# A change to a kernel

A Trainium2 kernel in raw Bass. Each change is traced through the code before it is run; then its result is given, and at the end why.

## The inputs

The reference program's inputs, by name, type and shape:

~~~text
L0_attn_x: float32 [8, 512, 128]
L0_attn_w_norm: float32 [128]
L0_attn_W_in: float32 [128, 96]
L0_attn_b_in: float32 [96]
L0_attn_W_x: float32 [32, 32]
L0_attn_b_x: float32 [32]
L0_attn_W_dt: float32 [32, 32]
L0_attn_b_dt: float32 [32]
L0_attn_W_out: float32 [32, 128]
L0_attn_b_out: float32 [128]
L0_ffn_W_r: float32 [128, 128]
L0_ffn_W_k: float32 [128, 128]
L0_ffn_W_v: float32 [128, 128]
L0_ffn_mu_r: float32 [128]
L0_ffn_mu_k: float32 [128]
L1_attn_f_in_proj: float32 [512, 128]
L1_attn_f_conv_w: float32 [256, 1, 4]
L1_attn_f_conv_b: float32 [256]
L1_attn_f_x_proj: float32 [96, 256]
L1_attn_f_dt_w: float32 [256, 64]
L1_attn_f_dt_b: float32 [256]
L1_attn_f_A_log: float32 [256, 16]
L1_attn_f_D: float32 [256]
L1_attn_f_out_proj: float32 [128, 256]
L1_attn_b_in_proj: float32 [512, 128]
L1_attn_b_conv_w: float32 [256, 1, 4]
L1_attn_b_conv_b: float32 [256]
L1_attn_b_x_proj: float32 [96, 256]
L1_attn_b_dt_w: float32 [256, 64]
L1_attn_b_dt_b: float32 [256]
L1_attn_b_A_log: float32 [256, 16]
L1_attn_b_D: float32 [256]
L1_attn_b_out_proj: float32 [128, 256]
L1_attn_ln_g: float32 [128]
L1_attn_ln_b: float32 [128]
L1_ffn_Wg: float32 [128, 8]
L1_ffn_We: float32 [128, 128]
L1_ffn_be: float32 [128]
L2_attn_Wq: float32 [128, 128]
L2_attn_Wkv: float32 [256, 128]
L2_attn_Wo: float32 [128, 128]
L2_ffn_Wr: float32 [128, 16]
L2_ffn_Wg: float32 [16, 128, 64]
L2_ffn_Wu: float32 [16, 128, 64]
L2_ffn_Wd: float32 [16, 64, 128]
L2_ffn_Sg: float32 [128, 128]
L2_ffn_Su: float32 [128, 128]
L2_ffn_Sd: float32 [128, 128]
L3_attn_Wqkv: float32 [384, 128]
L3_attn_bqkv: float32 [384]
L3_attn_Wo: float32 [128, 128]
L3_attn_bo: float32 [128]
L3_attn_wq: float32 [8]
L3_attn_wk: float32 [8]
L3_ffn_gate_W: float32 [128, 8]
L3_ffn_gate_b: float32 [8]
L3_ffn_expert_W: float32 [8, 128, 128]
L3_ffn_expert_b: float32 [8, 128]
~~~

## The kernel

This version passes the check below. Parts that the changes do not touch are left out, as marked.

~~~python
from contextlib import ExitStack
import numpy as np
import concourse.bass as bass
from concourse import mybir
F32 = mybir.dt.float32
BF16 = mybir.dt.bfloat16
ALU = mybir.AluOpType
ACT = mybir.ActivationFunctionType
AX = mybir.AxisListType
B, T, D = 8, 512, 128
NT = T // 128
PAD = 3
H, DH = 16, 8
NS, DR = 16, 64
NEG = -1e30
GROUPS = [
    [("cen", 128, 128), ("cenh", 128, 128), ("avg", 128, 128), ("ident", 128, 128), ("rev8", 128, 8), ("rev16", 128, 16),
     ("wr", 128, 128), ("wk", 128, 128), ("wv", 128, 128), ("mur", 128, 1), ("muk", 128, 1)],
    [("win", 128, 96), ("wn", 128, 1), ("bin", 32, 3), ("wx", 32, 32), ("bx", 32, 1), ("wdt", 32, 32),
     ("bdt", 32, 1), ("wout", 32, 128), ("bout", 128, 1),
     ("l1g", 128, 8), ("l1e", 128, 128), ("l1b", 128, 1)],
    [(p + n, r, c) for p in ("mf_", "mb_") for n, r, c in
# ... lines 23 to 31 left out
PASSING = ["ones", "upper", "mq", "mt"]
COLS = {}
EDGE = [0]
# ... lines 35 to 41 left out
WIDTH = EDGE[-1]
ORDER = {
# ... lines 44 to 157 left out
def numbered(text, *keys):
    return " ".join(text.replace("#", k) for k in keys)
LN = {"pe": "cen avg", "act": "sq ln rs", "dve": "h"}
LN1 = {"pe": "cen avg", "act": "hc sq ln rs", "dve": "h"}
def chain(pe="", act="", dve="", pool="", ln=LN):
    mine = {"pe": pe, "act": act, "dve": dve, "pool": pool}
    return {e: (ln.get(e, "") + " " + mine[e]).split() for e in mine}
ROUTER = "mx d v m mask sums rec "
KINDS = {
# ... lines 167 to 187 left out
    def __init__(self, strand, kind, b):
        self.strand, self.kind, self.b, self.of = strand, kind, b, {}
        for e, names in KINDS[kind].items():
            for n in names:
                assert (n, e) not in self.of
                strand.total[e] += 1
                self[n, e] = strand.total[e]
        self.after = []
    def pe(self, n):
        return self.strand.pe, self[n, "pe"]
    def act(self, n):
        return self.strand.act, self[n, "act"]
    def dve(self, n):
        return self.strand.dve, self[n, "dve"]
    def pool(self, n):
        return self.strand.pool, self[n, "pool"]
class Strand:
    def __init__(self, sem, name):
        self.name = name
        self.pe, self.act, self.dve, self.pool = (sem(name + "_" + e) for e in ("pe", "act", "dve", "pool"))
        self.total = {"pe": 0, "act": 0, "dve": 0, "pool": 0}
        self.sent = {"pe": 0, "act": 0, "dve": 0, "pool": 0}
    def given(self, e, sem, j, n):
        self.sent[e] += 1
        assert self.sent[e] == j[n, e], (j.kind, e, n)
        return sem, 1
    def by_pe(self, j, n):
        return self.given("pe", self.pe, j, n)
    def by_act(self, j, n):
        return self.given("act", self.act, j, n)
    def by_dve(self, j, n):
        return self.given("dve", self.dve, j, n)
    def by_pool(self, j, n):
        return self.given("pool", self.pool, j, n)
def weave(order, strands):
    at = 0
    while at < len(order):
        name, end = order[at], at + 1
        while end < len(order) and order[end].isdigit():
            end += 1
        for _ in range(int(order[at + 1:end])):
            next(strands[name])
        at = end
    for name in strands:
        for _ in strands[name]:
            pass
def build(nc, xin, wts, cst, out):
    with ExitStack() as ctx:
        def sb(name, shape, dt=F32):
            return ctx.enter_context(nc.sbuf_tensor(name, shape, dt))
        def sem(name):
            return ctx.enter_context(nc.semaphore(name))
        W = sb("W", [128, WIDTH])
        def w(name, lo=0, hi=None):
            at, rows, cols = COLS[name]
            return W[0:rows, at + lo:at + (cols if hi is None else hi)]
        NX = 6
        tX = [sb(f"X{b}", [128, T])[:, :] for b in range(NX)]
        X = [tX[b % NX] for b in range(B)]
        psum = [ctx.enter_context(nc.psum_tensor(f"ps{i}", [128, 512], F32)) for i in range(5)]
        PL, PM, PS = (p[:, :] for p in psum[0:3])
        PF = [p[:, :] for p in psum[3:5]]
        PR, PO = (ctx.enter_context(nc.psum_tensor(f"ps{i}", [128, m, 512], F32)) for i, m in ((5, 2), (7, 1)))
        PA = [PR[:, 0, :], PR[:, 1, :], PO[:, 0, :]]
        eps = sb("eps", [128, 5])
        e5, e8, e6, one, half = (eps[:, i:i + 1] for i in range(5))
# ... lines 254 to 256 left out
        identb, upb, oneb, mqb, mtb = (sb(n, [128, 128], BF16) for n in ("identb", "upb", "oneb", "mqb", "mtb"))
# ... lines 258 to 264 left out
        rows = {p: nc.dram_tensor("rows" + p, (32, T), F32, kind="Internal").ap() for p in "fb"}
        NB, NBB, NH = 3, 2, 3
# ... lines 267 to 269 left out
        NG = 3
        tF = [sb(f"tF{i}", [128, T]) for i in range(NG)]
        NC = 3
        cr = [sb(f"cr{i}", [128, T]) for i in range(NC)]
        shares = nc.dram_tensor("shares", (16, T), F32, kind="Internal").ap()
        hN, rN = sb("hN", [128, T]), sb("rN", [128, T])
        NP = 2
# ... lines 277 to 282 left out
        parts = [[nc.dram_tensor(f"parts{i}{k}", (3, 128, T), BF16, kind="Internal").ap() for k in range(2)] for i in range(2)]
        class Small:
            def __init__(self, n, m):
                self.d, self.e, self.v, self.mask = (sb(f"{n}{i}", [128, NT, m]) for i in ("d", "e", "v", "mask"))
                if m == 16:
                    self.mask2, self.v2 = sb(n + "mask2", [128, NT, m]), sb(n + "v2", [128, NT, m])
                self.s = sb(n + "s", [128, 8, NT])
                self.mk = sb(n + "mk", [128, NT, 8], BF16)
        smL, smF = Small("smL", 8), Small("smF", 16)
        def row(t, n):
            return t[:, n, :]
        def over(ap, n):
            return ap.unsqueeze(2).broadcast_to([128, NT, n])
        L, M, F, A, X_ = (Strand(sem, n) for n in "LMFAX")
# ... lines 297 to 300 left out
        s_bs, s_cs = [sem(f"s_bs{i}") for i in range(NB)], [sem(f"s_cs{i}") for i in range(NB)]
        s_a, s_h, s_y, s_yp, s_bp, s_cp, s_cv = (sem("s_" + n) for n in ("a", "h", "y", "yp", "bp", "cp", "cv"))
        s_cr, s_shares = [sem(f"s_cr{i}") for i in range(NC)], sem("s_shares")
        s_dq, s_dk, s_bo = (sem(n) for n in ("s_dq", "s_dk", "s_bo"))
        s_qs, s_ks, s_nm = ([sem(f"{n}{g}") for g in range(2)] for n in ("s_qs", "s_ks", "s_nm"))
        s_mx, s_red, s_sc, s_ex, s_pv, s_strip = (sem("s_" + n) for n in ("mx", "red", "sc", "ex", "pv", "strip"))
        SET = {n: i + 1 for i, n in enumerate(
            ("eps", "om", "wr2", "wk2", "l0", "identb", "carry", "cst", "win", "mw", "am", "g", "bo"))}
        STEPS = range(-1, B + 3)
# ... lines 310 to 357 left out
        EXPERTS = [j for j in jf.values() if j.kind != "l1"]
        NTH = {id(j): i for i, j in enumerate(EXPERTS)}
        def load_of(j, i):
            return 8 * NTH[id(j)] + i - 1
        def share_free(n):
            return EXPERTS[n // 8].pool(f"w{n % 8 + 1}")
        ATT = {(b, int(n == "a3")): i for i, (b, n) in enumerate(ja)}
        BATCHES = range(B)
        SEQ = [(k, p, s) for k in BATCHES for p in "fb" for s in range(NS)]
        EARLY = 3 * NS
        def c_dve(n):
            return n < EARLY or n % 2 == 1
        def times_b_done(n, g=1):
            return s_bp, 2 * n + 1 + g
        def times_c_done(n):
            mine = sum(c_dve(m) == c_dve(n) for m in range(n + 1))
            return (s_cv, mine) if c_dve(n) else (s_cp, 2 * mine)
        def added(n):
            return s_y, n // NS + 1 if n < EARLY else EARLY // NS + n - EARLY + 1
        def state_free(n):
            return (s_yp, n + 1) if n < EARLY else added(n)
        def tops(l3):
            if l3:
                return [([(i, qt, a, 0)], T) for i in range(8) for qt in range(NT) for a in range(2)]
            out = []
            for i in range(0, 8, 4):
                for qt, k in ((0, 4), (1, 2), (2, 1), (3, 1)):
                    nk = 128 * (qt + 1)
                    out += [([(f + d, qt, a, d * nk) for d in range(k)], nk) for f in range(i, i + 4, k) for a in range(2)]
            return out
        def weights(l3):
            tiles = [[(kt, 0, T)] for kt in range(NT)] if l3 else [[(0, 0, T)], [(1, 0, 384)], [(2, 0, 256), (3, 256, 128)]]
            return [(g, p, t) for g in range(2) for p in range(4) for t in tiles]
        FIRST = 8
        TOPS, UNITS = [tops(0), tops(1)], [weights(0), weights(1)]
        KINDS_A = [int(n == "a3") for _, n in ja]
        def bank_of(u):
            return u % 2 if u < FIRST else (2, 0, 1)[(u - FIRST) % 3]
        def last_in_bank(u):
            return max((v for v in range(u) if bank_of(v) == bank_of(u)), default=None)
        def tops_of(n):
            return sum(len(TOPS[l]) for l in KINDS_A[:n])
        def units_of(n, pair=0):
            return sum(len(UNITS[l]) for l in KINDS_A[:n]) + (pair * len(UNITS[KINDS_A[n]]) // 8 if pair else 0)
        def tensor_engine(eng):
            def mm(o, l, r, start=True, stop=True, skip_group_check=False):
                return eng.matmul(o, l, r, start=start, stop=stop, skip_group_check=skip_group_check)
            def ln(j, x, A, Bk, r, cen="cen"):
                k = j.strand
                for s, v in j.after:
                    eng.wait_ge(s, v)
                mm(A, w(cen), x).then_inc(*k.by_pe(j, "cen"))
                yield
                eng.wait_ge(*j.act("sq"))
                mm(Bk, w("avg"), r[:, :]).then_inc(*k.by_pe(j, "avg"))
                yield
            def ln1(j, x, P, r, cen="cen"):
                k = j.strand
                for s, v in j.after:
                    eng.wait_ge(s, v)
                mm(P, w(cen), x).then_inc(*k.by_pe(j, "cen"))
                yield
                eng.wait_ge(*j.act("sq"))
                mm(P, w("avg"), r[:, :]).then_inc(*k.by_pe(j, "avg"))
                yield
            def ffn0(j):
# ... lines 424 to 426 left out
                mm(PL, wk1, hc, stop=False)
                mm(PL, wk2[:, :], hp, start=False).then_inc(*L.by_pe(j, "K"))
                yield
                eng.wait_ge(*j.act("relu"))
                mm(PL, wr1, hc, stop=False)
                mm(PL, wr2[:, :], hp, start=False).then_inc(*L.by_pe(j, "R"))
                yield
                eng.wait_ge(*j.act("sig"))
# ... lines 435 to 452 left out
            def logits(j, o, h, wr, n):
                for i in range(NT):
                    last = mm(o[:, i * n:(i + 1) * n], h[:, i * 128:(i + 1) * 128], w(wr))
                last.then_inc(*j.strand.by_pe(j, "lg"))
# ... lines 457 to 482 left out
            def lnm(j):
                if j.b == 0:
                    eng.wait_ge(s_w[2], 16)
                yield from ln1(j, X[j.b], PM, rM)
# ... lines 487 to 524 left out
            def fin(j):
                eng.wait_ge(*j.dve("sum"))
                yield from ln1(j, y1["f"], PM, rM, "cenh")
            def transpose_shares(j, n, o):
                eng.wait_ge(*j.dve("c"))
                for i in range(NT):
                    last = mm(o[0:n, i * 128:(i + 1) * 128], smF.e[:, i, 0:n], w("ident"))
                last.then_inc(*F.by_pe(j, "T"))
            def ffn2(j):
                O, W = PF
# ... lines 535 to 541 left out
                def gate(u):
                    if u == 0 and j.b == 0:
                        eng.wait_ge(s_set, SET["g"])
                    if u:
                        eng.wait_ge(*j.dve(f"pr{u - 1}"))
                    mm(W, w("l2g", 128 * u - 128, 128 * u) if u else w("sg"), hF[:, :]).then_inc(*F.by_pe(j, f"G{u}"))
                def up(u):
                    eng.wait_ge(*j.dve(f"sl{u}"))
                    mm(W, w("l2u", 128 * u - 128, 128 * u) if u else w("su"), hF[:, :]).then_inc(*F.by_pe(j, f"U{u}"))
                def down(u):
                    eng.wait_ge(*(j.pool(f"w{u}") if u else j.dve("pr0")))
                    mm(O, w("l2d", 128 * u - 128, 128 * u) if u else w("sd"), tF[u % NG][:, :], start=u == 0,
                       stop=u == 8).then_inc(*F.by_pe(j, f"D{u}"))
                gate(0)
# ... lines 556 to 576 left out
            def ffn3(j):
                O, W = PF
# ... lines 579 to 586 left out
                eng.wait_ge(*j.act("cr"))
                mm(O, w("l3b"), rF[0:8, :], start=True, stop=False).then_inc(*F.by_pe(j, "bias"))
                yield
                for i in range(1, 9):
                    eng.wait_ge(*j.pool(f"w{i}"))
                    mm(O, w("l3w", 128 * i - 128, 128 * i), tF[i % NG][:, :], start=False, stop=i == 8).then_inc(
                        *F.by_pe(j, f"D{i}"))
                    yield
# ... lines 595 to 618 left out
            def maxima(j, l3, before):
                n = ATT[j.b, l3]
                for u, (pieces, nk) in enumerate(TOPS[l3]):
                    if pieces[0][0] % 4 == 0 and pieces[0][1:3] == (0, 0):
                        eng.wait_ge(s_qs[pieces[0][0] // 4], 192 * (n + 1))
                        eng.wait_ge(s_ks[pieces[0][0] // 4], 192 * (n + 1))
                    if last_in_bank(u) is not None:
                        eng.wait_ge(s_red, tops_of(n) + last_in_bank(u) + 1)
                    elif n:
                        eng.wait_ge(*(before.dve("x") if bank_of(u) == 2 else (s_ex, 2 * units_of(n))))
                    elif bank_of(u) < 2:
                        eng.wait_ge(*added(EARLY - 1))
                    o, k = PA[bank_of(u)], len(pieces)
                    for i, qt, a, c in pieces:
                        t = mm(o[:, c:c + nk], Qs[64 * a:64 * a + 48, i, 128 * qt:128 * qt + 128], Ks[64 * a:64 * a + 48, i, 0:nk],
                               start=c == 0, skip_group_check=True)
                    if not l3:
                        to = o[:, 0:k * nk].rearrange("p (k c) -> p k c", k=k)[:, :, nk - 128:nk]
                        t = mm(to, identb[:, :], mqb[:, :].unsqueeze(1).broadcast_to([128, k, 128]), start=False,
                               skip_group_check=True)
                    t.then_inc(s_mx, 1)
                    yield
                eng.wait_ge(*j.dve("n3"))
                o, cb = PA[0][0:48, 0:256].bitcast(BF16), cbN[:, :, :, :].rearrange("p t k e -> p (t k e)")
                for i in range(NT):
                    t = eng.transpose(o[:, i * 128:(i + 1) * 128], cb[:, i * 48:(i + 1) * 48], identb[:, :])
                t.then_inc(*X_.by_pe(j, "T"))
                yield
            def attention(j, l3):
                n, name = ATT[j.b, l3], "a3" if l3 else "a2"
                O = PA[2]
                def scores(e, a):
                    g, p, tiles = UNITS[l3][e]
                    i, m = 4 * g + p, units_of(n) + e
                    if 2 * e % len(UNITS[l3]) == 0:
                        eng.wait_ge(s_nm[g], 32 * (n + 1))
                    if e:
                        eng.wait_ge(s_ex, 2 * m - 1 + a)
                    for kt, c, nq in tiles:
                        t = mm(PA[a][:, c:c + nq], Ks[64 * a:64 * a + 51, i, 128 * kt:128 * kt + 128],
                               Qs[64 * a:64 * a + 51, i, T - nq:T], start=c == 0, skip_group_check=True)
                    if l3:
                        t.then_inc(s_sc, 1)
                def mask(e, a):
                    if not l3:
                        k = len(UNITS[l3][e][2])
                        to = PA[a][:, 0:256 * k].rearrange("p (k c) -> p k c", k=k)[:, :, 0:128]
                        mm(to, identb[:, :], mtb[:, :].unsqueeze(1).broadcast_to([128, k, 128]), start=False,
                           skip_group_check=True).then_inc(s_sc, 1)
                def values(e):
                    g, p, tiles = UNITS[l3][e]
                    m, per = units_of(n) + e, len(UNITS[l3]) // 2
                    eng.wait_ge(s_strip, 16 * n + 8 * g + 2 * p + 2)
                    eng.wait_ge(s_ex, 2 * (m + 1))
                    if e == 0 and n:
                        eng.wait_ge(*j.after[-1])
                    if e == per:
                        eng.wait_ge(*j.dve("on0"))
                    for kt, c, nq in tiles:
                        for a in range(2):
                            t = mm(O[64 * a:64 * a + 64, T - nq:T], strips[2 * (p % 2) + a][:, kt, 24 - 8 * p:88 - 8 * p],
                                   tN[m % NP][:, a, c:c + nq], start=e % per == 0, stop=e % per == per - 1 and kt == NT - 1,
                                   skip_group_check=True)
                    t.then_inc(s_pv, 1)
                for e in range(len(UNITS[l3])):
                    scores(e, 0)
                    scores(e, 1)
                    mask(e, 0)
                    mask(e, 1)
                    yield
                    if e:
                        values(e - 1)
                        yield
                values(len(UNITS[l3]) - 1)
                yield
                eng.wait_ge(*j.dve("on1"))
                if j.b == 0:
                    eng.wait_ge(s_w[5 if l3 else 4], 16)
                if l3 and j.b == 0:
                    mm(O[:, 0:1], w("a3o"), w("a3bv")).then_inc(s_bo, 1)
                    yield
# ... lines 700 to 715 left out
            def strand_m():
                for (b, n), j in jm.items():
                    if n in ("mf", "mb"):
                        yield from pre(j, n[1])
                    elif n in ("pf", "pb"):
                        yield from post(j, n[1])
                    else:
                        yield from (lnm if n == "ln" else fin)(j)
            def strand_s():
                for n, (k, p, s) in enumerate(SEQ[:EARLY]):
                    if n and s == 0:
                        eng.wait_ge(*added(n - 1))
                    eng.wait_ge(*times_c_done(n))
                    for g in range(2):
                        last = mm(PA[g], w("ident"), rh[n % NH][:, g, :], start=s == 0, stop=s == NS - 1)
                    last.then_inc(s_yp, 1)
                    yield
            def strand_f():
                for (b, n), j in jf.items():
                    if n == "l1":
                        yield from l1(j, PF[1], PF[0], hF[:, :], smF, ln(j, X[b], PF[1], PF[0], rF))
                    else:
                        yield from (ffn2 if n in ("f0", "f1") else ffn3)(j)
            def strand_x():
                before = None
                for (b, n), j in jx.items():
                    yield from maxima(j, int(n == "a3"), before)
                    before = ja[b, n]
            def strand_a():
                for (b, n), j in ja.items():
                    yield from attention(j, int(n == "a3"))
            weave(ORDER["pe"], {"L": strand_l(), "M": strand_m(), "S": strand_s(), "F": strand_f(), "X": strand_x(), "A": strand_a()})
        def vector_engine(eng):
            tt, ts, stt = eng.tensor_tensor, eng.tensor_scalar, eng.scalar_tensor_tensor
            red, cp = eng.tensor_reduce, eng.tensor_copy
            def setup():
# ... lines 752 to 764 left out
                eng.memset(hA[:, 0:PAD], 0.0).then_inc(s_set, 1)
                cp(identb[:, :], w("ident")).then_inc(s_set, 1)
                for i in range(2):
                    last = eng.memset(carry[i][0][:, :], 0.0)
                last.then_inc(s_set, 1)
                eng.wait_ge(s_cst, 16)
                for i, to in enumerate((oneb, upb, mqb, mtb)):
                    last = cp(to[:, :], rh[0][:, 0, 128 * i:128 * i + 128])
                last.then_inc(s_set, 1)
                eng.wait_ge(s_w[1], 16)
# ... lines 775 to 778 left out
            def setup_later():
                eng.wait_ge(s_w[2], 16)
                for p in "fb":
                    for c in (w(f"m{p}_cw"), w(f"m{p}_cb")):
                        ts(c, c, 0.5, None, ALU.mult)
                    last = ts(w(f"m{p}_in", 256, 512), w(f"m{p}_in", 256, 512), 0.5, None, ALU.mult)
                last.then_inc(s_set, 1)
                eng.wait_ge(s_seta, 1)
                ts(Am[:, :], Am[:, :], -1.0, None, ALU.mult).then_inc(s_set, 1)
            def ln(j, o, A, r):
                eng.wait_ge(*j.act("rs"))
                tt(o, A, r[:, :], ALU.mult).then_inc(*j.strand.by_dve(j, "h"))
                yield
            def ln1(j, o, P):
                eng.wait_ge(*j.act("rs"))
                tt(o, o, P, ALU.mult).then_inc(*j.strand.by_dve(j, "h"))
                yield
            def ffn0(j):
                yield from ln1(j, hA[:, PAD:], PL)
                eng.wait_ge(*j.pe("V"))
                stt(tL[:, 0, :], tL[:, 0, :], 1.0, PL, ALU.add, ALU.mult).then_inc(*L.by_dve(j, "rv"))
                yield
# ... lines 801 to 819 left out
            def pick(j, sm, n, rev, scores, first, names):
# ... lines 821 to 834 left out
                eng.wait_ge(*j.dve(m))
                out = (sm.mask if first else sm.mask2)[:, :, 0:n]
                tt(out, vv, over(mx, n), ALU.is_equal).then_inc(*k.by_dve(j, mask))
            def router(j, sm, o, n, rev, floor=None):
                k = j.strand
                l3 = o[:, 0:NT * n].rearrange("p (t e) -> p t e", e=n)
                d, e = sm.d[:, :, 0:n], sm.e[:, :, 0:n]
                eng.wait_ge(*j.pe("lg"))
                if floor is not None:
                    tt(d, l3, w("l3gb").unsqueeze(1).broadcast_to([128, NT, n]), ALU.add).then_inc(*k.by_dve(j, "gb"))
                    eng.wait_ge(*j.dve("gb"))
                    ts(d, d, floor, None, ALU.max).then_inc(*k.by_dve(j, "floor"))
# ... lines 847 to 851 left out
                eng.wait_ge(*j.dve("d"))
                pick(j, sm, n, rev, d, True, (None, "v", "m", "mask"))
                yield
                eng.wait_ge(*j.act("ex"))
# ... lines 856 to 859 left out
            def l1(j, A, Bk, sm, y, which, norm):
                k = j.strand
                yield from norm
                yield from router(j, sm, A, 8, "rev8")
                mask = sm.mask[:, :, 0:8]
                eng.wait_ge(*j.dve("mask"))
                cp(sm.mk[:, :, :], mask).then_inc(*k.by_dve(j, "mk"))
                yield
                old, new, loc = carry[which][j.b % 2], carry[which][(j.b + 1) % 2], sm.v[:, :, 0:8]
                eng.wait_ge(*j.pe("C"))
                tt(loc, Bk[:, 0:32].rearrange("p (t e) -> p t e", e=8),
                   old[:, :].unsqueeze(1).broadcast_to([128, NT, 8]), ALU.add).then_inc(*k.by_dve(j, "loc"))
                tt(new[:, :], Bk[:, 32:40], old[:, :], ALU.add).then_inc(*k.by_dve(j, "new"))
                eng.wait_ge(*j.dve("loc"))
                stt(loc, loc, 512.0, mask, ALU.is_le, ALU.mult).then_inc(*k.by_dve(j, "keep"))
                eng.wait_ge(*j.dve("keep"))
                red(row(sm.s, 4), loc, AX.X, ALU.add).then_inc(*k.by_dve(j, "gate"))
# ... lines 877 to 885 left out
            def lnm(j):
                yield from ln1(j, hM[j.b % 2][:, :], PM)
# ... lines 888 to 903 left out
            def post(j, p):
                for m in range(2):
                    eng.wait_ge(*j.act(f"z{m}"))
                    stt(dt[p][:, m, :], dt[p][:, m, :], 1.0, PM, ALU.add, ALU.mult).then_inc(*M.by_dve(j, f"zs{m}"))
                    yield
# ... lines 909 to 922 left out
            def top_two(j, sm, n, rev):
                e, mask, mask2, e2 = (x[:, :, 0:n] for x in (sm.e, sm.mask, sm.mask2, sm.d))
                stt(e2, mask, -2.0, e, ALU.mult, ALU.add).then_inc(*F.by_dve(j, "e2"))
                eng.wait_ge(*j.dve("e2"))
                pick(j, sm, n, rev, e2, False, ("eq2", "v2", "m2", "mask2"))
                eng.wait_ge(*j.dve("mask2"))
                tt(mask, mask, mask2, ALU.add).then_inc(*F.by_dve(j, "both"))
                eng.wait_ge(*j.dve("both"))
            def ffn2(j):
                O, W = PF
                if (j.b, j) == (0, jf[0, "f0"]):
                    eng.wait_ge(s_w[3], 16)
                    ts(w("l2g"), w("l2g"), 0.5, None, ALU.mult)
                    eng.wait_ge(s_w[4], 16)
                    ts(w("sg"), w("sg"), 0.5, None, ALU.mult).then_inc(s_set, 1)
                yield from ln(j, hF[:, :], W, rF)
                yield from router(j, smF, O, 16, "rev16")
                e, mask = smF.e[:, :, :], smF.mask[:, :, :]
                eng.wait_ge(*j.dve("mask"))
                top_two(j, smF, 16, "rev16")
                yield
                stt(e, e, 0.5, mask, ALU.mult, ALU.mult).then_inc(*F.by_dve(j, "half"))
                eng.wait_ge(*j.dve("half"))
                tt(e, e, over(row(smF.s, 2), 16), ALU.mult).then_inc(*F.by_dve(j, "c"))
                eng.wait_ge(*j.dve("c"))
                yield
                for u in range(9):
                    g = tF[u % NG][:, :]
                    eng.wait_ge(*j.act(f"si{u}"))
                    stt(g, g, 1.0, W, ALU.add, ALU.mult).then_inc(*F.by_dve(j, f"sl{u}"))
                    yield
                    eng.wait_ge(*j.dve(f"sl{u}"))
                    eng.wait_ge(*j.pe(f"U{u}"))
                    if u:
                        tt(g, g, W, ALU.mult).then_inc(*F.by_dve(j, f"pr{u}"))
                    else:
                        stt(g, g, 0.5, W, ALU.mult, ALU.mult).then_inc(*F.by_dve(j, "pr0"))
                    yield
                eng.wait_ge(*j.pe("D8"))
                tt(X[j.b], X[j.b], O, ALU.add).then_inc(*F.by_dve(j, "x"))
                yield
            def ffn3(j):
                O, W = PF
                yield from ln(j, hF[:, :], W, rF)
                yield from router(j, smF, W, 8, "rev8", 1e-4)
                e, mask = smF.e[:, :, 0:8], smF.mask[:, :, 0:8]
                eng.wait_ge(*j.dve("rec"))
                tt(e, e, over(row(smF.s, 2), 8), ALU.mult).then_inc(*F.by_dve(j, "p"))
                eng.wait_ge(*j.dve("p"))
                top_two(j, smF, 8, "rev8")
                yield
                stt(e, e, 0.1, mask, ALU.max, ALU.mult).then_inc(*F.by_dve(j, "top"))
                eng.wait_ge(*j.dve("top"))
                red(row(smF.s, 5), e, AX.X, ALU.add).then_inc(*F.by_dve(j, "tot"))
                eng.wait_ge(*j.dve("tot"))
                eng.reciprocal(row(smF.s, 7), row(smF.s, 5)).then_inc(*F.by_dve(j, "rt"))
                eng.wait_ge(*j.dve("rt"))
                stt(e, e, 0.25, over(row(smF.s, 7), 8), ALU.mult, ALU.mult).then_inc(*F.by_dve(j, "c"))
                eng.wait_ge(*j.dve("c"))
                yield
                eng.wait_ge(*j.pe("D8"))
                tt(X[j.b], X[j.b], O, ALU.add).then_inc(*F.by_dve(j, "x"))
                yield
            def prep(j, l3):
                n = ATT[j.b, l3]
                yield from ln1(j, hA[:, PAD:], PL)
                qk = (("q", tL[:, 0, :], tL[:, 2, :], spl[0]), ("k", tL[:, 1, :], tL[:, 3, :], spl[1]))
                if l3:
                    for c, q, r, sp in qk:
                        eng.wait_ge(*j.act("rs" + c))
                        stt(q, q, w("a3w" + c), r, ALU.mult, ALU.mult).then_inc(*L.by_dve(j, "n" + c))
# ... lines 994 to 1001 left out
            def maxima(j, l3):
                n = ATT[j.b, l3]
                for u, (pieces, nk) in enumerate(TOPS[l3]):
                    (i, qt, a, _), k, o = pieces[0], len(pieces), PA[bank_of(u)]
                    eng.wait_ge(s_mx, tops_of(n) + u + 1)
                    red(nmx[:, 4 * qt + 2 * (i // 4) + a, i % 4:i % 4 + k], o[:, 0:k * nk].rearrange("p (k c) -> p k c", k=k), AX.X,
                        ALU.max, negate=True).then_inc(s_red, 1)
                    yield
                eng.wait_ge(s_red, tops_of(n + 1))
# ... lines 1011 to 1019 left out
                eng.wait_ge(*j.pe("T"))
                cp(cTN[:, :], PA[0][0:48, 0:256].bitcast(BF16)).then_inc(*X_.by_dve(j, "ct"))
                yield
            def attention(j, l3):
                O = PA[2]
# ... lines 1025 to 1040 left out
            def strand_l():
                for (b, n), j in jl.items():
                    if n == "l1":
                        yield from l1(j, PL, PL, smL, tL[:, 0, :], 0, ln1(j, hA[:, PAD:], PL))
                    elif n in ("p2", "p3"):
                        yield from prep(j, int(n == "p3"))
                    else:
                        yield from (att0 if n == "at" else ffn0)(j)
            def strand_m():
                for (b, n), j in jm.items():
                    if n in ("mf", "mb"):
                        if (b, n) == (0, "mf"):
                            setup_later()
                            yield
                        yield from pre(j, n[1])
                    elif n in ("pf", "pb"):
                        yield from post(j, n[1])
                    else:
                        yield from (lnm if n == "ln" else fin)(j)
            def strand_s():
                def add_state(n):
                    k, p, s = SEQ[n]
                    eng.wait_ge(*times_c_done(n))
                    if s:
                        eng.wait_ge(*added(n - 1))
                    else:
                        eng.wait_ge(*jm[k, "m" + p].act("yi1"))
                    tt(xi[p][:, :, :], xi[p][:, :, :], rh[n % NH][:, :, :], ALU.add).then_inc(s_y, 1)
                def add_sum(n):
                    k, p, s = SEQ[n]
                    eng.wait_ge(s_yp, n + 1)
                    eng.wait_ge(*jm[k, "m" + p].act("yi1"))
                    tt(xi[p][:, :, :], xi[p][:, :, :], PR[:, :, :], ALU.add).then_inc(s_y, 1)
                for n, (k, p, s) in enumerate(SEQ):
                    for g in range(2):
                        eng.wait_ge(*times_b_done(n, g))
                        if n >= NH:
                            eng.wait_ge(*state_free(n - NH))
                        eng.wait_ge(s_a, 2 * n + g + 1)
                        eng.tensor_tensor_scan(rh[n % NH][:, g, :], PS, rb[n % NBB][:, g, :], 0.0, ALU.mult,
                                               ALU.add).then_inc(s_h, 1)
                        yield
                    if c_dve(n):
                        eng.wait_ge(s_cs[n % NB], 16 * (n // NB + 1))
                        eng.wait_ge(s_h, 2 * n + 2)
                        tt(rh[n % NH][:, :, :], rh[n % NH][:, :, :],
                           cs[n % NB][:, :].unsqueeze(1).broadcast_to([128, 2, T]), ALU.mult).then_inc(s_cv, 1)
                        yield
                    if n < EARLY:
                        if s == NS - 1:
                            add_sum(n)
                            yield
                    else:
                        if s >= 1:
                            add_state(n - 1)
                            yield
                        if s == NS - 1:
                            add_state(n)
                            yield
            def strand_f():
                for (b, n), j in jf.items():
                    if n == "l1":
                        yield from l1(j, PF[1], PF[0], smF, tF[0][:, :], 1, ln(j, hF[:, :], PF[1], rF))
                    else:
                        yield from (ffn2 if n in ("f0", "f1") else ffn3)(j)
            def strand_x():
                for (b, n), j in jx.items():
                    yield from maxima(j, int(n == "a3"))
            def strand_a():
                for (b, n), j in ja.items():
                    yield from attention(j, int(n == "a3"))
# ... lines 1112 to 1114 left out
        def scalar_engine(eng):
            act, table = eng.activation, [None]
            LE, EO = "natural_log_exp_and_others", "exp_and_others"
            def use(*names):
                if table[0] not in names:
                    table[0] = names[0]
                    eng.preload_act_table_set(names[0])
            def ln(j, A, Bk, r, e):
                k = j.strand
                eng.wait_ge(*j.pe("cen"))
                act(r[:, :], A, ACT.Square).then_inc(*k.by_act(j, "sq"))
                yield
                yield from root(j, Bk, r[:, :], e, "avg", "ln", "rs")
            def root(j, Bk, r, e, avg, ln_, rs):
                k = j.strand
                use(LE)
                eng.wait_ge(*j.pe(avg))
                act(r, Bk, ACT.Ln, bias=e).then_inc(*k.by_act(j, ln_))
                yield
                use(EO, LE)
                eng.wait_ge(*j.act(ln_))
                act(r, r, ACT.Exp, scale=-0.5).then_inc(*k.by_act(j, rs))
                yield
            def ln1(j, P, h, r):
                k = j.strand
                eng.wait_ge(*j.pe("cen"))
                act(h, P, ACT.Copy).then_inc(*k.by_act(j, "hc"))
                yield
                act(r[:, :], P, ACT.Square).then_inc(*k.by_act(j, "sq"))
                yield
                yield from root(j, P, P, e5, "avg", "ln", "rs")
# ... lines 1146 to 1158 left out
            def att0(j):
                A = Bk = PL
# ... lines 1161 to 1180 left out
                eng.wait_ge(*j.act("dt"))
                act(a, z, ACT.Identity, bias=half[0:32, :], scale=-0.5).then_inc(*L.by_act(j, "na"))
                yield
            def l1(j, Bk, sm, y, norm):
                k = j.strand
                yield from norm
                eng.wait_ge(*j.pe("Y"))
                act(y, Bk, ACT.Identity, bias=w("l1b")).then_inc(*k.by_act(j, "y"))
                yield
                use(EO, LE)
                eng.wait_ge(*j.dve("d"))
                act(sm.e[:, :, 0:8], sm.d[:, :, 0:8], ACT.Exp).then_inc(*k.by_act(j, "ex"))
                yield
            def lnm(j):
                yield from ln1(j, PM, hM[j.b % 2][:, :], rM)
                eng.wait_ge(*j.dve("h"))
                act(rev[j.b % 2][:, :], hM[j.b % 2][:, ::-1], ACT.Copy).then_inc(*M.by_act(j, "rev"))
                yield
            def pre(j, p):
# ... lines 1200 to 1230 left out
                for g in range(2):
                    act(xi[p][:, g, :], xi[p][:, g, :], ACT.Copy, scale=w(f"m{p}_dd", g, g + 1)).then_inc(
                        *M.by_act(j, f"yi{g}"))
                    yield
            def post(j, p, to):
                eng.wait_ge(s_a, 64 * j.b + (32 if p == "f" else 64))
                for m in range(2):
                    use(EO)
                    eng.wait_ge(*j.pe(f"z{m}"))
                    act(dt[p][:, m, :], PM, ACT.Tanh).then_inc(*M.by_act(j, f"z{m}"))
                    yield
                use(EO)
                eng.wait_ge(*j.pe("o"))
                act(to, PM, ACT.Tanh, scale=0.5).then_inc(*M.by_act(j, "sg"))
                yield
            def take_shares(j, o, n):
                eng.wait_ge(*j.pe("T"))
                act(rF[0:n, :], o[0:n, :], ACT.Copy).then_inc(*F.by_act(j, "cr"))
            def ffn2(j):
                yield from ln(j, PF[1], PF[0], rF, e5)
                def silu(u):
                    use(EO)
                    eng.wait_ge(*j.pe(f"G{u}"))
                    if u >= NG:
                        eng.wait_ge(*j.pe(f"D{u - NG}"))
                    act(tF[u % NG][:, :], PF[1], ACT.Tanh).then_inc(*F.by_act(j, f"si{u}"))
                use(EO, LE)
                eng.wait_ge(*j.dve("d"))
# ... lines 1259 to 1266 left out
            def ffn3(j):
                yield from ln(j, PF[1], PF[0], rF, e5)
                use(EO, LE)
                eng.wait_ge(*j.dve("d"))
                act(smF.e[:, :, 0:8], smF.d[:, :, 0:8], ACT.Exp).then_inc(*F.by_act(j, "ex"))
                yield
                take_shares(j, PF[1], 8)
                yield
# ... lines 1275 to 1306 left out
            def attention(j, l3):
                n = ATT[j.b, l3]
                R0, R1, O = PA
                for e, (g, p, tiles) in enumerate(UNITS[l3]):
                    m, nq = units_of(n) + e, sum(t[2] for t in tiles)
                    use(EO, LE)
                    for a in range(2):
                        eng.wait_ge(s_sc, 2 * m + a + 1)
                        if m >= NP:
                            eng.wait_ge(s_pv, m - NP + 1)
                        act(tN[m % NP][:, a, 0:nq], PA[a][:, 0:nq], ACT.Exp).then_inc(s_ex, 1)
                        yield
                    if 2 * (e + 1) % len(UNITS[l3]) == 0:
                        eps_ = {0: 0.0, 1: 0.0} if l3 else {0: eps[32:64, 1:2], 1: eps[96:128, 1:2]}
                        use(LE)
# ... lines 1322 to 1329 left out
            def strand_l():
                eng.wait_ge(s_set, SET["eps"])
                for (b, n), j in jl.items():
                    if (b, n) == (0, "at"):
                        eng.wait_ge(s_set, SET["win"])
                    if n == "l1":
                        yield from l1(j, PL, smL, tL[:, 0, :], ln1(j, PL, hA[:, PAD:], rL))
                    elif n in ("p2", "p3"):
                        yield from prep(j, int(n == "p3"))
                    else:
                        yield from (att0 if n == "at" else ffn0)(j)
# ... lines 1341 to 1356 left out
            def strand_s():
                for n, (k, p, s) in enumerate(SEQ):
                    if s == 0:
                        eng.wait_ge(*jm[k, "m" + p].dve("dt1"))
                    if n == 0:
                        eng.wait_ge(s_set, SET["am"])
                    for g in range(2):
                        use(EO, LE)
                        if n or g:
                            eng.wait_ge(s_h, 2 * n + g)
                        at = 32 * "fb".index(p) + 16 * g + s
                        act(PS, dt[p][:, g, :], ACT.Exp, scale=Am[:, at:at + 1]).then_inc(s_a, 1)
                        yield
            def strand_f():
                for (b, n), j in jf.items():
                    if n == "l1":
                        yield from l1(j, PF[0], smF, tF[0][:, :], ln(j, PF[1], PF[0], rF, e5))
                    else:
                        yield from (ffn2 if n in ("f0", "f1") else ffn3)(j)
            def strand_a():
                for (b, n), j in ja.items():
                    yield from attention(j, int(n == "a3"))
            weave(ORDER["act"], {"L": strand_l(), "M": strand_m(), "S": strand_s(), "F": strand_f(), "A": strand_a()})
        def pool_engine(eng):
            tt = eng.tensor_tensor
            def strand_l():
                for (b, n), j in jl.items():
                    if n in ("f0", "at", "f1"):
                        eng.wait_ge(*j.dve("y" if n == "at" else "rv"))
                        tt(X[b], X[b], tL[:, 0, :], ALU.add).then_inc(*L.by_pool(j, "x"))
                        yield
            def strand_m():
                for (b, n), j in jm.items():
                    p = n[1]
                    if n in ("mf", "mb"):
                        eng.wait_ge(*j.dve("dt1"))
                        tt(du[p][:, :, :], dt[p][:, :, :], xi[p][:, :, :], ALU.mult).then_inc(*M.by_pool(j, "du"))
                        yield
                    elif n in ("pf", "pb"):
                        eng.wait_ge(*j.dve("zs1"))
                        eng.wait_ge(*added(32 * b + (15 if p == "f" else 31)))
                        tt(xi[p][:, :, :], xi[p][:, :, :], dt[p][:, :, :], ALU.mult).then_inc(*M.by_pool(j, "yz"))
                        yield
            def strand_s():
                def times_c(n):
                    for g in range(2):
                        eng.wait_ge(s_cs[n % NB], 16 * (n // NB + 1))
                        eng.wait_ge(s_h, 2 * n + g + 1)
                        h = rh[n % NH][:, g, :]
                        tt(h, h, cs[n % NB][:, :], ALU.mult).then_inc(s_cp, 1)
                        yield
                for n, (k, p, s) in enumerate(SEQ):
                    for g in range(2):
                        if s == 0:
                            eng.wait_ge(*jm[k, "m" + p].pool("du"))
                        eng.wait_ge(s_bs[n % NB], 16 * (n // NB + 1))
                        if n >= NBB:
                            eng.wait_ge(s_h, 2 * (n - NBB) + g + 1)
                        tt(rb[n % NBB][:, g, :], du[p][:, g, :], bs[n % NB][:, :], ALU.mult).then_inc(s_bp, 1)
                        yield
                    if s and not c_dve(n - 1):
                        yield from times_c(n - 1)
                    if s == NS - 1 and not c_dve(n):
                        yield from times_c(n)
            def strand_f():
                for j in EXPERTS:
                    for i in range(1, 9):
                        n, t = load_of(j, i), tF[i % NG][:, :]
                        eng.wait_ge(s_cr[n % NC], 16 * (n // NC + 1))
                        if j.kind == "ffn2":
                            eng.wait_ge(*j.dve(f"pr{i}"))
                            tt(t, t, cr[n % NC][:, :], ALU.mult).then_inc(*F.by_pool(j, f"w{i}"))
                        else:
                            if i == 1:
                                eng.wait_ge(*j.dve("h"))
                            if i > NG:
                                eng.wait_ge(*j.pe(f"D{i - NG}"))
                            tt(t, hF[:, :], cr[n % NC][:, :], ALU.mult).then_inc(*F.by_pool(j, f"w{i}"))
                        yield
            def strand_a():
                for (b, name), j in ja.items():
                    n = ATT[b, int(name == "a3")]
                    eng.wait_ge(*jl[b, "p" + name[1]].act("v"))
                    for g in range(2):
                        for p in range(4):
                            pair = 8 * n + 4 * g + p
                            if pair >= 2:
                                eng.wait_ge(s_pv, units_of((pair - 2) // 8, (pair - 2) % 8 + 1))
                            for a in range(2):
                                eng.tensor_copy(strips[2 * (p % 2) + a][:, :, 24:32],
                                                V9[n % 2][:, :, 8 * a + 4 * g + p, :]).then_inc(s_strip, 1)
                            yield
# ... lines 1449 to 1457 left out
        def sync_engine(eng):
            dma = eng.dma_start
            def strand_m():
                for (b, n), j in jm.items():
                    if n in ("mf", "mb"):
                        eng.wait_ge(*j.act("pj"))
                        dma(rows[n[1]], tM[64:96, 0, :]).then_inc(s_rows[n[1]], 16)
                        yield
            def strand_s():
                for n, (k, p, s) in enumerate(SEQ):
                    if s == 0:
                        eng.wait_ge(s_rows[p], 16 * (k + 1))
                    if n >= NB:
                        eng.wait_ge(*times_b_done(n - NB))
                    dma(bs[n % NB][:, :], rows[p][s:s + 1, :].broadcast_to([128, T])).then_inc(s_bs[n % NB], 16)
                    yield
                    if n >= NB:
                        eng.wait_ge(*times_c_done(n - NB))
                    dma(cs[n % NB][:, :], rows[p][16 + s:17 + s, :].broadcast_to([128, T])).then_inc(s_cs[n % NB], 16)
                    yield
            QB, KB = (0, 0, 0, 1, 1, 2), (0, 1, 2, 0, 1, 0)
            def strand_p():
                eng.wait_ge(s_setg, 1)
                for (b, name), j in ja.items():
# ... lines 1482 to 1488 left out
                    for g in range(2):
                        for i, (s_d, s_st, st, pieces) in enumerate(((s_dq, s_qs, Qs, QB), (s_dk, s_ks, Ks, KB))):
                            eng.wait_ge(s_d, 16 * (n + 1))
                            if n:
                                eng.wait_ge(s_sc, 2 * units_of(n - 1, 4 * (g + 1)))
                            for a in range(2):
                                for m, part in enumerate(pieces):
# ... lines 1496 to 1499 left out
            def strand_x():
                for j in jx.values():
                    eng.wait_ge(*j.dve("ct"))
                    for g in range(2):
                        for a in range(2):
                            dma(Qs[64 * a + 48:64 * a + 51, 4 * g:4 * g + 4, :],
                                cTN[24 * g + 12 * a:24 * g + 12 * a + 12, :]).then_inc(s_nm[g], 16)
                    yield
            def strand_f():
                for (b, n), j in jf.items():
                    if n != "l1":
# ... lines 1511 to 1515 left out
                        for i in range(1, 9):
                            m = load_of(j, i)
                            if m >= NC:
                                eng.wait_ge(*share_free(m - NC))
                            src = (shares[2 * i - 2:2 * i, :].unsqueeze(0).broadcast_to([64, 2, T]) if two
                                   else shares[i - 1:i, :].broadcast_to([128, T]))
                            dma(cr[m % NC][:, :], src).then_inc(s_cr[m % NC], 16)
                            yield
                    if n == "f3":
# ... lines 1525 to 1533 left out
            dma(rh[0][:, 0, :], cst[:, :]).then_inc(s_cst, 16)
            for i in range(1, len(GROUPS)):
                dma(W[:, EDGE[i]:EDGE[i + 1]], wts[:, EDGE[i]:EDGE[i + 1]]).then_inc(s_w[i], 16)
            for b in range(1, NX):
# ... lines 1538 to 1547 left out
def layout(i):
# ... lines 1549 to 1555 left out
    c["rev8"], c["rev16"] = np.tile(8 - np.arange(8), (128, 1)), np.tile(16 - np.arange(16), (128, 1))
# ... lines 1557 to 1567 left out
    def halves(a):
        a = a.reshape(2, 128, -1)
        return np.concatenate([a[0], a[1]], axis=1)
# ... lines 1571 to 1589 left out
    c["a3wq"], c["a3wk"] = np.tile(i["L3_attn_wq"], 16)[:, None], np.tile(i["L3_attn_wk"], 16)[:, None]
    c["l3g"], c["l3gb"] = i["L3_ffn_gate_W"], np.tile(i["L3_ffn_gate_b"], (128, 1))
# ... lines 1592 to 1594 left out
    for n, (at, rows, cols) in COLS.items():
        table[0:rows, at:at + cols] = c[n]
    return table, np.concatenate([c[n] for n in PASSING], axis=1).astype(np.float32)
def kernel(**inputs):
# ... lines 1599 to 1604 left out
    xin = nc.dram_tensor("xin", (B, D, T), F32, kind="ExternalInput").ap()
    wts = nc.dram_tensor("wts", (128, WIDTH), F32, kind="ExternalInput").ap()
    cst = nc.dram_tensor("cst", (128, 512), F32, kind="ExternalInput").ap()
    out = nc.dram_tensor("out", (B, D, T), F32, kind="ExternalOutput").ap()
# ... lines 1609 to 1612 left out
~~~

## The check

Each version is built for the chip and then run in the instruction-level simulator with its race detector on. The run must end, and the outputs must be finite and agree with the reference within bounds. A version can fail by a data race, a semaphore race, a deadlock, NaN or inf, wrong values, a read of memory that it has not written, or a refusal by the build. The simulator fills memory that was never written with NaN and refuses most reads of bytes that still belong to an earlier tile. The race detector takes semaphore waits and drains, with what follows from them, as order. Queue order serves between TensorE's matmuls and transposes, except in the row-tile case below; on another engine it does not order a compute instruction's write after an earlier compute instruction's read, whatever the distance. It also counts as data races, when nothing orders them, two engines on one PSUM bank and 32-partition quadrant, reads included; two matmuls from different row tiles of one tiling mode into one bank and quadrant; and two Pool instructions in which different Q7 cores both read or both write the same 16 partitions, the cores being counted from each operand's start partition. A wait on an engine's compute instruction covers its earlier compute instructions. Most reads of SBUF or PSUM bytes last written under another tensor's name are refused, padding included.

## Change 1, to the kernel above

~~~diff
--- before.py
+++ after.py
@@ -659,12 +659,16 @@
                                Qs[64 * a:64 * a + 51, i, T - nq:T], start=c == 0, skip_group_check=True)
                     if l3:
                         t.then_inc(s_sc, 1)
-                def mask(e, a):
-                    if not l3:
-                        k = len(UNITS[l3][e][2])
-                        to = PA[a][:, 0:256 * k].rearrange("p (k c) -> p k c", k=k)[:, :, 0:128]
-                        mm(to, identb[:, :], mtb[:, :].unsqueeze(1).broadcast_to([128, k, 128]), start=False,
-                           skip_group_check=True).then_inc(s_sc, 1)
+                def masks(e):
+                    k = len(UNITS[l3][e][2])
+                    for half in range(2):
+                        for a in range(2):
+                            r = 64 * ((a + half) % 2)
+                            to = PA[a][:, 0:256 * k].rearrange("p (k c) -> p k c", k=k)[:, :, 0:128]
+                            t = mm(to, identb[r:r + 64, :], mtb[r:r + 64, :].unsqueeze(1).broadcast_to([64, k, 128]), start=False,
+                                   skip_group_check=True)
+                            if half:
+                                t.then_inc(s_sc, 1)
                 def values(e):
                     g, p, tiles = UNITS[l3][e]
                     m, per = units_of(n) + e, len(UNITS[l3]) // 2
@@ -683,8 +687,8 @@
                 for e in range(len(UNITS[l3])):
                     scores(e, 0)
                     scores(e, 1)
-                    mask(e, 0)
-                    mask(e, 1)
+                    if not l3:
+                        masks(e)
                     yield
                     if e:
                         values(e - 1)
~~~

### Trace

1. The diff, hunk by hunk.
- Hunk 1: `mask(e, a)` becomes `masks(e)`. One matmul of 128 rows per bank becomes two matmuls of 64 rows per bank, with operands `identb[r:r + 64, :]` and `mtb[r:r + 64, :]`, `r = 64 * ((a + half) % 2)`. It touches `PA[0]` and `PA[1]` (the two banks of `PR`), `identb`, `mtb` and `s_sc`, which is now incremented under `if half`.
- Hunk 2: the calls `mask(e, 0)`, `mask(e, 1)` become `if not l3: masks(e)`. The `yield` positions stay.

2. The l3 path. Before, `mask` did nothing for `l3`; now `masks` is not called. `scores` still carries `if l3: t.then_inc(s_sc, 1)`. The instruction stream for `a3` is identical, so the rest concerns `a2` only.

3. The loop by hand. With `l3 = 0`, `weights` gives tiles `[(0,0,512)]`, `[(1,0,384)]`, `[(2,0,256),(3,256,128)]`, 2 x 4 x 3 = 24 units, k = 1, 1, 2 repeating. A row tile is set by the operands' start partition, as the Trainium skill page "TensorE: Matmul & The Clock Gate" states: the row comes from where `lhsT` and `rhs` start in SBUF, the column from where the output starts in PSUM. Issue order within one unit:
- S0: `scores(e, 0)`, rows 0..50 (`Ks[0:51]`), writes `PA[0]`.
- S1: `scores(e, 1)`, rows 64..114, writes `PA[1]`.
- M1: half 0, a 0, r = 0, writes `PA[0]`.
- M2: half 0, a 1, r = 64, writes `PA[1]`.
- M3: half 1, a 0, r = 64, writes `PA[0]`, increments `s_sc`.
- M4: half 1, a 1, r = 0, writes `PA[1]`, increments `s_sc`.

4. Shapes and legality. `lhsT` is [64, 128] bf16, `rhs` is [64, k, 128] bf16, both start at partition r in {0, 64}, a legal tile position. The output `to` is [128, k, 128] fp32 from partition 0. For k = 1 it is columns 0:128. For k = 2 it is `PA[a][:, 0:512]` viewed as two blocks of 256, columns 0:128 and 256:384, inside one 2 KiB bank. No new allocation. Nothing here gives the build a ground to refuse.

5. Writers of the operands. `identb` comes from `cp(identb[:, :], w("ident"))` and `mtb` from the loop over `(oneb, upb, mqb, mtb)` in `setup`, both on all 128 partitions. The new reads are halves of the bytes the old `mask` read, at the same place in the stream. The waits on `s_set` before them are left out; every byte read is written under its own name by those two copies.

6. Arithmetic. The old matmul adds `identb.T @ mtb = mtb`. With r = 0 the product `identb[0:64].T @ mtb[0:64]` holds `mtb` rows 0..63 on output partitions 0..63 and zeros on 64..127; r = 64 gives the complement. Each bank receives r = 0 once and r = 64 once (M1 and M3; M4 and M2). The sum is `mtb`. Are the written-bits set for `start=False`? Unit 0: S0 with `start=c == 0` writes columns 0:512, covering 0:128. Unit 2: tile (2,0,256) starts the group on 0:256, tile (3,256,128) writes 256:384 without start and sets those bits. Both mask blocks lie on written columns, so M1 to M4 accumulate. In serial execution the values equal the old ones.

7. Counts of `s_sc`. Two increments per unit, a = 0 first (M3), a = 1 second (M4), as before. ScalarE waits `eng.wait_ge(s_sc, 2 * m + a + 1)`. For n = 0: e = 0 waits 1 and 2; e = 11 waits 23 and 24; e = 23 waits 47 and 48. `strand_p` waits `2 * units_of(n - 1, 4 * (g + 1))`, i.e. 24 and 48 past the base for an `a2` block. All counts are reached by the same increments from one engine. No wait is starved and none can be met by a different increment. The removed `mask` held no `wait_ge`, so no wait leaves with it.

8. ScalarE against TensorE on the banks. Does the Exp read of `PA[0]` overlap a later write? It waits for M3, the last write to `PA[0]` in the unit, and a wait on an instruction covers the earlier ones. M4 writes `PA[1]`, another bank. The read of `PA[1]` waits for M4. The next `scores(e + 1, a)` waits `s_ex >= 2 * m - 1 + a`: for m = 1, a = 0 that is 1, the Exp of unit 0 on `PA[0]`; a = 1 gives 2. These waits close the cross-engine pairs.

9. TensorE neighbours within half 0. M1 follows S0 in `PA[0]`: both start at row 0. M2 follows S1 in `PA[1]`: both start at row 64. Same row tile in each pair, so queue order serves under the check's rule.

10. TensorE neighbours within half 1. Is M3 ordered after M1 and S0? M3 uses rows 64..127 and writes `PA[0]` columns 0:128 on all four quadrants. M1 uses rows 0..63, the same 64-row by 128-column shape, and writes the same bytes. These are different row tiles of one tiling mode in one bank and quadrant. Between them stands only M2: `masks` contains no `eng.wait_ge`, M1 has no `then_inc`, and there is no drain. The Trainium skill page "PSUM — Partial Sum Buffer" says that different row tiles cannot access one bank at the same time, that software must synchronise them, and that such a pair was measured to raise the collision error. The check's rule withholds queue order across row tiles, so the one intervening matmul on another bank does not order the pair. M1 and M3 race.

11. The same holds on `PA[1]`: M2 (r = 64) and M4 (r = 0) write identical bytes with only M3 between them, and TensorE does not wait on M3's increment of `s_sc`. S0 against M3 and S1 against M4 are further cross-row pairs with no wait between that orders them. The old mask used all 128 rows, a different tiling mode from the 51-row scores, so it formed no such pair.

12. Remaining places. Unit e + 1's S0 (row 0) against unit e's M3 (row 64) in `PA[0]`: S0 waits on `s_ex`, whose Exp waited on M3's increment, so that pair is ordered through ScalarE. `values` writes `PA[2]` and is unchanged. The number of `yield`s is unchanged, so `weave` interleaves as before. The tail of `attention` is left out and is untouched by the diff.

13. Weighing. Shapes, initialised reads, sums and semaphore counts hold (steps 4 to 8). The one fault is the unordered pair of matmuls from row tiles 0 and 64 into one bank, M1 with M3 in `PA[0]`, then M2 with M4 in `PA[1]`. It arises in unit 0 of the first `a2` attention on every schedule, as no wait exists between the two. The forecast is that the race detector reports a PSUM data race there.

Verdict before the run: it fails with a data race (chance of passing: 4 in 100).

### Result

The version failed with a data race.

~~~text
PsumBankConflict: PSUM bank conflict (core 0): PE WRITE(ps5) and the earlier PE WRITE(ps5) both use PSUM bank 5, partitions 0-31, and nothing orders them: the earlier instruction is PE instruction #482 and engine PE is only synchronized with PE instructions through #478. PSUM collision: two Tensor Engine matmuls from different row tiles (stationary operands at SBUF partitions 0 and 64, tiling mode 64x128) write the same PSUM bank quadrant (partitions 0-127 and 0-127) without ordering. The PE array runs different row tiles of one tiling mode concurrently; on trn2 this is NRT error 1004 (PSUM_COLLISION) at 4 or more fp32 columns per matmul and silently wrong sums at 1-2 columns.
Prior Instruction I-3612 :  PE Matmult out=[dt.float32@ps5_set:[[1024, 128], [1, 128]]] in=[dt.bfloat16@mtb_set:[[128, 64], [1, 128]], dt.bfloat16@identb_set:[[128, 64], [1, 128]]] start_tensor_calc=False stop_tensor_calc=True tile_size=(64, 128) tile_position=(0, 0) 
Current Instruction I-3614 :  PE Matmult out=[dt.float32@ps5_set:[[1024, 128], [1, 128]]] in=[dt.bfloat16@mtb_set+8192:[[128, 64], [1, 128]], dt.bfloat16@identb_set+8192:[[128, 64], [1, 128]]] start_tensor_calc=False stop_tensor_calc=True tile_size=(64, 128) tile_position=(64, 0)  update:S[s_sc]++1
~~~

## Trying a fix

Step 10 found this: #482 (I-3612) is M1, from partition 0, and I-3614 is M3, from partition 64, both in ps5; PE is synchronized only through #478. Step 11's M2 and M4 repeat it. A repair needs a completion wait between the halves; one wait serves both banks.

~~~diff
--- before.py
+++ after.py
@@ -304,5 +304,5 @@
         s_dq, s_dk, s_bo = (sem(n) for n in ("s_dq", "s_dk", "s_bo"))
         s_qs, s_ks, s_nm = ([sem(f"{n}{g}") for g in range(2)] for n in ("s_qs", "s_ks", "s_nm"))
-        s_mx, s_red, s_sc, s_ex, s_pv, s_strip = (sem("s_" + n) for n in ("mx", "red", "sc", "ex", "pv", "strip"))
+        s_mx, s_red, s_sc, s_ex, s_pv, s_strip, s_msk = (sem("s_" + n) for n in ("mx", "red", "sc", "ex", "pv", "strip", "msk"))
         SET = {n: i + 1 for i, n in enumerate(
             ("eps", "om", "wr2", "wk2", "l0", "identb", "carry", "cst", "win", "mw", "am", "g", "bo"))}
@@ -663,4 +663,6 @@
                     k = len(UNITS[l3][e][2])
                     for half in range(2):
+                        if half:
+                            eng.wait_ge(s_msk, 2 * (KINDS_A[:n].count(0) * len(UNITS[0]) + e + 1))
                         for a in range(2):
                             r = 64 * ((a + half) % 2)
@@ -668,6 +670,5 @@
                             t = mm(to, identb[r:r + 64, :], mtb[r:r + 64, :].unsqueeze(1).broadcast_to([64, k, 128]), start=False,
                                    skip_group_check=True)
-                            if half:
-                                t.then_inc(s_sc, 1)
+                            t.then_inc(s_sc if half else s_msk, 1)
                 def values(e):
                     g, p, tiles = UNITS[l3][e]
~~~

M1 and M2 each raise `s_msk`, and M3 waits for both, so M3 and M4 follow them and the earlier S0 and S1. Only `a2` units count: 2 in the first unit, 48 after a block, which `KINDS_A[:n].count(0)` carries past `a3` blocks. The wait depends only on earlier TensorE instructions, so it cannot deadlock alone. `s_sc` keeps its counts. The remaining risks are the one extra semaphore and a second fault hidden behind the first; both look small. Chance of passing: 92 in 100.

The patched version passed the check.

The run confirms that the split mask, with the `s_msk` wait, passes the check; it was not run on a chip. The patch cures the fault: the second-half matmul of each bank follows the first-half one's completion. It gives up the overlap between the halves, and M3 also waits for M2, which its own bank does not need. Inside a half, M1 and M2, and M3 and M4, stay unordered.

## Why change 1 failed

The Trainium skill page "PSUM — Partial Sum Buffer" and the message give the rule: two matmuls from different row tiles of one tiling mode may not write one bank and quadrant unless software orders them.

Before the change, each bank got a single full 128-row mask matmul in each `a2` unit, and the score matmuls from rows 0 and 64 went to separate banks.

A chip can meet this fault: at 128 columns per matmul, the page and the message both give error 1004 (not run on a chip).

The trace in hindsight. Step 10 decided it, and its pair is the one reported. The message confirms that the build accepts both halves (step 4). Its 128-column output has k = 1, which fits unit 0 (step 13); that unit is likely, not named.

The second pair, of step 11, was not reported; the patched version orders it by the same wait. The tiling mode of the 51-row scores (steps 9 and 11) is inferred, and no message shows it.

The patched version keeps the split matmuls and the reads of `identb` and `mtb`, and it passes, which bears out the sums of step 6 within the bounds of the check and the written operands of step 5.

To carry over. When matmuls take operands that start at different partitions, as the pieces of a split matmul do, list the PSUM bank and quadrant each one writes. Two of them from different row tiles of one tiling mode in one bank and quadrant need an order between them that a semaphore wait or a drain makes; alternating banks in issue order does not order them.
